# A change to a kernel

A Trainium2 kernel in Tile for eight cores. Each change is traced through the code before it is run; then its result is given, and at the end why.

## The inputs

From the reference program:

~~~python
kernel_name = 'mk_xattn_ffn_d1_seqx_r4_d0751e'
~~~

The reference program's inputs, by name, type and shape, before any split over the cores:

~~~text
x: bfloat16 [16, 256, 256]
ctx_1024: bfloat16 [16, 256, 256]
L0_ffn_gate_w: bfloat16 [8, 256]
L0_ffn_gate_b: bfloat16 [8]
L0_ffn_w1: bfloat16 [8, 1024, 256]
L0_ffn_b1: bfloat16 [8, 1024]
L0_ffn_w2: bfloat16 [8, 256, 1024]
L0_ffn_b2: bfloat16 [8, 256]
~~~

## The kernel

This version passes the check below.

~~~python
import math
import concourse.bass as bass
from concourse import mybir
from concourse.kernels.custom_comms.operand import get_peer_info
from concourse.libnrt import ArmIdentity, PhysicalAddress
bf = mybir.dt.bfloat16
f32 = mybir.dt.float32
f16 = mybir.dt.float16
i32 = mybir.dt.int32
u32 = mybir.dt.uint32
A = mybir.AluOpType
AF = mybir.ActivationFunctionType
AX = mybir.AxisListType
ET = mybir.EngineType
GROUPS = [list(range(8))]
MASK = -1.0e18
EPS = 1e-5
C = 32
ES = 128
XCENG = "VVVV"
RELU = "SSSSSSSS SSSSSSSS SSSSSSSS SSSSSSSS".split()
ORDER = """
PZ:0 PM: PZ:2 PZ:3 PZ:1 PMf: LNa:1 LNa:0 LNb:1 LNb:0 XC:1 XC:0 GCa: QK:0,3 QK:0,1 VT:3 GCb: QK:0,0 GCd: QKs:0,3 QK:0,2
LNs:0 QK:1,1 LNa:2 GCt: QKs:0,2 VT:2 QK:1,3 GCc: VT:1 QKs:0,1 QK:1,2 LNs:1 QKs:1,3 LNb:2 VT:0 MX:0 LNs:2 QK:1,0 EXp:0
XC:2 QKs:1,2 QK:2,3 EXs:0 QKs:1,1 AV:0,1 AV:0,0 WT1p:0 AV:0,2 WT2p:1 AV:0,3 WT1s:0 QK:2,1 DNa:0 AVs:0,3 QK:2,0 WT2s:1
MX:1 AVs:0,2 QK:2,2 AVs:0,0 DNp:0 LNa:3 AVs:0,1 DNb:0 WBp: EXp:1 X1a:0 WT2p:0 WBs: EXs:1 LNb:3 X1b:0 WT1p:1 AV:1,1 XC:3
BNa:0 R1t:0 QK:3,2 QKs:2,3 R1c:0 BNb:0 AV:1,3 QK:3,1 R1l:0 RS:0 AV:1,2 WT1s:1 AVs:1,3 R2a:0 Z:0 QK:3,0 AVs:1,2 AV:1,0
LNs:3 R2b:0 DNa:1 AVs:1,1 WT2s:0 R2c:0 AVs:1,0 DNp:1 R2d:0 QKs:2,2 DNb:1 R2e:0 X1a:1 RK:0 QKs:2,1 R2f:0 X1b:1 R2g:0 MX:2
R1t:1 R2h:0 R2i:0 R1c:1 QK:3,3 DP:0 PTm:0 R1l:1 DPc:0 BNa:1 EXp:2 QKs:3,3 BNb:1 NPC: EXs:2 DS:0 RS:1 QKs:3,2 AV:2,1
AV:2,2 PTs:0 QKs:3,1 R2a:1 AV:2,0 R2b:1 L1:0,0 R2c:1 MX:3 Z:1 L1:0,1 RL:0,0 R2d:1 AV:2,3 L1:0,2 RL:0,1 EXp:3 L1:0,3
RL:0,2 R2e:1 DNa:2 L1:0,4 PTc:0 EXs:3 RK:1 AVs:2,3 RL:0,4 R2f:1 R2g:1 L1:0,5 R2h:1 AV:3,1 AVs:2,2 AV:3,3 RL:0,5 DP:1
RL:0,3 AV:3,2 AVs:2,1 DPc:1 L1:0,6 DNa:3 DNp:2 AVs:2,0 RL:0,6 L1:0,7 DNb:2 R2i:1 DS:1 DNp:3 AVs:3,3 RL:0,7 DNb:3 X1a:2
PTm:1 AV:3,0 AVs:3,1 PTs:1 X1b:2 AVs:3,2 PTc:1 AVs:3,0 BNa:2 R1t:2 X1a:3 L1:1,0 R1c:2 L1:1,1 X1b:3 RL:1,0 R1l:2 BNb:2
BNa:3 RS:2 R1t:3 BNb:3 L1:1,2 RS:3 L2:0,0 R2a:2 Z:2 R2b:2 R1c:3 R2c:2 RL:1,2 R2d:2 R2e:2 RL:1,1 L1:1,3 Z:3 YC:0,0 RK:2
R1l:3 RL:1,3 R2f:2 R2g:2 L1:1,4 R2h:2 L1:1,5 R2a:3 RL:1,4 DP:2 R2b:3 RL:1,5 R2c:3 R2i:2 L1:1,6 R2d:3 R2e:3 L1:1,7 RL:1,6
RK:3 L2:0,1 DPc:2 R2f:3 FBa: R2g:3 RL:1,7 R2h:3 DS:2 R2i:3 PTm:2 DP:3 YC:0,1 PTs:2 FBb: L2:1,1 DPc:3 FBc: RT:0 PTc:2
L1:2,0 YC:1,1 PTm:3 L1:2,1 DS:3 PTs:3 FB: L1:2,2 PTc:3 RL:2,1 CB:0 RL:2,0 L1:2,3 CBv:0 RL:2,2 L1:2,4 GA:0 L2:1,0 RL:2,4
RL:2,3 L1:2,5 YC:1,0 L1:2,6 RL:2,5 L1:2,7 RT:1 RL:2,6 L1:3,0 RL:2,7 L1:3,1 RL:3,0 L1:3,2 RL:3,1 CB:1 RL:3,2 L1:3,3 CBv:1
L1:3,4 L1:3,5 GA:1 L2:2,0 RL:3,5 RL:3,4 RL:3,3 L1:3,6 YC:2,0 L1:3,7 RL:3,6 L2:2,1 RL:3,7 L2:3,1 YC:2,1 RT:2 L2:3,0
YC:3,1 YC:3,0 CB:2 RT:3 CBv:2 GA:2 CB:3 CBv:3 GA:3
"""
PHYS = {ArmIdentity(k, n=128).logical: k for k in range(128)}
def eight(mask, rank):
    bits = [b for b in range(16) if mask >> b & 1]
    bits = bits[-8:] if rank % 2 else bits[:8]
    return sum(1 << b for b in bits)
def input_shard_spec():
    s = ("core_a", "core_b", "hbm")
    return {"x": (None, s, None), "ctx_1024": (None, s, None)}
def kernel(tc, ins, outs):
    nc = tc.nc
    with (
        tc.sbuf_pool(name="cst", bufs=1) as cst,
        tc.sbuf_pool(name="wk", bufs=4) as wk,
        tc.psum_pool(name="pa", bufs=2) as pa,
        tc.psum_pool(name="pm", bufs=1) as pm,
        tc.psum_pool(name="pf", bufs=3) as pf,
        tc.psum_pool(name="py", bufs=2) as py,
    ):
        rcv = [cst.tile([128, 8, 2, C], bf, name=f"rcv{t}") for t in range(4)]
        yR = [cst.tile([128, 2, 256], bf, name=f"yR{t}") for t in range(4)]
        ev = [cst.tile([128, 8, 256], bf, name=f"ev{t}") for t in range(4)]
        shared = [t[:] for t in rcv + yR + ev]
        with (
            tc.collective(replica_groups=GROUPS, shared_outs=shared, sems=12) as cc,
            tc.manual_schedule(engines={ET.PE, ET.DVE, ET.Activation, ET.Pool, ET.SP}),
        ):
            body(tc, nc, ins, outs, cst, wk, pa, pm, pf, py, cc, rcv, yR, ev)
def body(tc, nc, ins, outs, cst, wk, pa, pm, pf, py, cc, rcv, yR, ev):
    V, G, S, T, Y = nc.vector, nc.gpsimd, nc.scalar, nc.tensor, nc.sync
    x_d = ins["x"].rearrange("b u d -> (b u) d").rearrange("(p j) d -> p j d", p=128)
    c_d = ins["ctx_1024"].rearrange("b u d -> (b u) d").rearrange("(p j) d -> p j d", p=128)
    x2_d = ins["x"].rearrange("b (u j) d -> u b j d", j=4)
    w1_d, w2_d, b1_d, b2_d = (ins["L0_ffn_" + n] for n in ("w1", "w2", "b1", "b2"))
    gw_d, gb_d = ins["L0_ffn_gate_w"], ins["L0_ffn_gate_b"]
    out_d = outs[0].rearrange("b (r u j) d -> j u b r d", r=8, j=4)
    nc.scalar.preload_act_table_set("natural_log_exp_and_others")
    xs = cst.tile([128, 4, 256], bf, name="xs")
    cs = cst.tile([128, 4, 256], bf, name="cs")
    gw_n = cst.tile([8, 256], bf, name="gw_n")
    gb_b = cst.tile([128, 8], bf, name="gb_b")
    Y.dma_start(out=xs[:, 0:2], in_=x_d[:, 0:2])
    S.dma_start(out=cs[:, 0:2], in_=c_d[:, 0:2])
    Y.dma_start(out=gw_n[:], in_=gw_d[:, :])
    Y.dma_start(out=xs[:, 2:4], in_=x_d[:, 2:4])
    S.dma_start(out=cs[:, 2:4], in_=c_d[:, 2:4])
    Y.dma_start(out=gb_b[:], in_=gb_d[:].unsqueeze(0).to_broadcast([128, 8]))
    W1n = cst.tile([128, 8, 256], bf, name="W1n")
    W2n = cst.tile([128, 2, 1024], bf, name="W2n")
    b1n = cst.tile([8, 128], bf, name="b1n")
    b2n = cst.tile([128, 256], bf, name="b2n")
    pid = nc.partition_id(engines=(ET.SP, ET.Activation))
    Y.dma_start(out=W1n[:], in_=w1_d[bass.ds(pid, 1), :, :].rearrange("a (c p) d -> p (a c) d", p=128))
    Y.dma_start(out=W2n[:], in_=w2_d[bass.ds(pid, 1), :, :].rearrange("a (c p) d -> p (a c) d", p=128))
    Y.dma_start(out=b1n[:], in_=b1_d[bass.ds(pid, 1), :].rearrange("a (c p) -> (a c) p", p=128))
    Y.dma_start(out=b2n[:], in_=b2_d[bass.ds(pid, 1), :].to_broadcast([128, 256]))
    xp = cst.tile([128, 4, 256], bf, name="xp2")
    for u in range(8):
        Y.dma_start(out=xp[16 * u:16 * u + 16], in_=x2_d[u])
    idb = cst.tile([128, 128], bf, name="idb")
    msk = cst.tile([128, 16, 16], bf, name="msk")
    ones_b = cst.tile([128, 128], bf, name="ones_b")
    tri = cst.tile([128, 128], bf, name="tri")
    idh = cst.tile([128, 128], f16, name="idh")
    idf = cst.tile([128, 128], f32, name="idf")
    io8 = cst.tile([128, 8], f32, name="io8")
    ioS = cst.tile([128, 8, C], f16, name="ioS")
    eC = cst.tile([1, 8], bf, name="eC")
    zb = cst.tile([128, 512], bf, name="zb")
    epsc = cst.tile([128, 2], f32, name="epsc")
    pi = cst.tile([128, 2], i32, name="pi")
    pf_ = cst.tile([128, 2], f32, name="pf_")
    npc = cst.tile([128, 1], f32, name="npc")
    thr = cst.tile([128, 8], f32, name="thr")
    jra = cst.tile([128, 4, 8], f32, name="jra")
    ovo = cst.tile([128, 4, 8], bf, name="ovo")
    fbi = cst.tile([1, 9], i32, name="fbi")
    gb = cst.tile([128, 8], f32, name="gb")
    V.memset(epsc[:, 0:1], EPS)
    V.memset(epsc[:, 1:2], math.log(0.25))
    V.memset(zb[:], 0.0)
    V.memset(ones_b[:], 1.0)
    V.memset(msk[:], 0.0)
    G.affine_select(out=idb[:], in_=ones_b[:], pattern=[[-1, 128]], compare_op=A.is_equal, fill=0.0,
                    base=0, channel_multiplier=1)
    G.affine_select(out=msk[:], in_=msk[:], pattern=[[1, 16], [-1, 16]], compare_op=A.is_ge, fill=MASK,
                    base=0, channel_multiplier=0)
    G.affine_select(out=tri[:], in_=ones_b[:], pattern=[[1, 128]], compare_op=A.is_ge, fill=0.0,
                    base=0, channel_multiplier=-1)
    G.iota(io8[:], [[1, 8]], base=0, channel_multiplier=0, allow_small_or_imprecise_dtypes=True)
    G.iota(eC[:], [[ES, 8]], base=0, channel_multiplier=0, allow_small_or_imprecise_dtypes=True)
    G.iota(thr[:], [[ES, 8]], base=C, channel_multiplier=0, allow_small_or_imprecise_dtypes=True)
    G.iota(pi[:, 0:1], [[1, 1]], base=0, channel_multiplier=1)
    G.iota(ioS[:], [[ES, 8], [1, C]], base=1, channel_multiplier=0, allow_small_or_imprecise_dtypes=True)
    V.tensor_copy(out=idf[:], in_=idb[:])
    V.tensor_copy(out=idh[:], in_=idb[:])
    prm = cst.tile([128, 128], bf, name="prm")
    prf = cst.tile([128, 128], f32, name="prf")
    def PM():
        S.copy(out=prm[:].rearrange("p (u b) -> p u b", u=8), in_=idb[:].rearrange("p (b u) -> p u b", u=8))
    def PMf():
        S.copy(out=prf[:], in_=prm[:])
    small = pm.tile([128, 512], f32, name="small")
    def warm(n):
        w = pf.tile([128, 512], f32, tag="f", name="warm")
        for _ in range(n):
            T.matmul(w[:], idb[:], zb[:], start=True, stop=True)
    gT = cst.tile([128, 2, 8], f32, name="gT")
    gwf = cst.tile([8, 256], f32, name="gwf")
    gsum = cst.tile([8, 2], f32, name="gsum")
    gwc = cst.tile([8, 256], f32, name="gwc")
    def GCa():
        S.activation(out=gwf[:], in_=gw_n[:], func=AF.Identity, accum_out=gsum[:, 0:1])
    def GCb():
        S.mul(gsum[:, 1:2], gsum[:, 0:1], -1.0 / 256)
    def GCd():
        S.activation(out=gwc[:], in_=gwf[:], func=AF.Identity, bias=gsum[:, 1:2])
    def GCt():
        for dc in range(2):
            T.transpose(small[:, 480 + dc * 8:488 + dc * 8], gwc[:, dc * 128:dc * 128 + 128], idf[0:8, 0:8])
    def GCc():
        S.copy(out=gT[:].rearrange("p a b -> p (a b)"), in_=small[:, 480:496])
    def NPC():
        V.tensor_scalar(out=pi[:, 1:2], in0=pi[:, 0:1], scalar1=4, scalar2=None, op0=A.arith_shift_right)
        V.tensor_copy(out=pf_[:], in_=pi[:])
        V.tensor_scalar(out=npc[:], in0=pf_[:, 1:2], scalar1=float(16 - ES), scalar2=pf_[:, 0:1], op0=A.mult, op1=A.subtract)
        V.tensor_scalar(out=npc[:], in0=npc[:], scalar1=-1.0, scalar2=None, op0=A.add)
    vt = cst.tile([128, 4, 16, 16], bf, name="vt")
    xc = cst.tile([128, 4, 256], bf, name="xc")
    QB = [(4 * b, 4 * b + 4, 4 * b + 4) for b in range(4)]
    XCE = [{"V": V, "G": G}[c] for c in XCENG]
    class H:
        pass
    st = [H() for _ in range(4)]
    def new(t, name, shape, dt):
        a = wk.tile(shape, dt, tag=name, name=name)
        setattr(st[t], name, a)
        return a
    def LNa(t):
        V.bn_stats(out=new(t, "bs", [128, 6], f32)[:], in_=xs[:, t, :])
    def LNb(t):
        V.bn_aggr(out=new(t, "mv", [128, 2], f32)[:], in_=st[t].bs[:])
    def XC(t):
        XCE[t].tensor_scalar(out=xc[:, t], in0=xs[:, t], scalar1=st[t].mv[:, 0:1], scalar2=None, op0=A.subtract)
    def LNs(t):
        lv = new(t, "lv", [128, 1], f32)
        rq = new(t, "rq", [128, 1], f32)
        S.activation(out=lv[:], in_=st[t].mv[:, 1:2], func=AF.Ln, bias=epsc[:, 0:1])
        S.activation(out=rq[:], in_=lv[:], func=AF.Exp, scale=-0.5, bias=epsc[:, 1:2])
    def VT(t):
        S.copy(out=vt[:, t].rearrange("p d k -> p k d"), in_=cs[:, t, :].rearrange("p (k d) -> p k d", d=16))
    pq01 = [cst.tile([128, 8, 8, 16], bf, name=f"pq01_{t}") for t in range(4)]
    def PZ(t):
        V.memset(pq01[t][:, 0:4, 4:8, :], 0.0)
    def QK(t, b):
        q0, q1, nk = QB[b]
        p = new(t, f"pq{b}", [128, 4, nk, 16], bf)[:] if b > 1 else pq01[t][:, q0:q1, 0:nk, :]
        qv = xc[:, t, :].rearrange("p (q d) -> p q d", d=16)
        kv = cs[:, t, :].rearrange("p (k d) -> p k d", d=16)
        (G if b == 1 else V).tensor_tensor(
            out=p, in0=qv[:, q0:q1, :].unsqueeze(2).to_broadcast([128, 4, nk, 16]),
            in1=kv[:, 0:nk, :].unsqueeze(1).to_broadcast([128, 4, nk, 16]), op=A.mult)
    def pqt(t, b):
        return pq01[t] if b == 1 else getattr(st[t], f"pq{b}")
    def PQ(t, b):
        n = {1: [128, 8, 8, 8], 2: [128, 4, 12, 8], 3: [128, 4, 16, 8]}[b]
        p = pqt(t, b)
        V.tensor_tensor(out=new(t, f"pr{b}", n, bf)[:], in0=p[:, :, :, 0:8], in1=p[:, :, :, 8:16], op=A.add)
    def QKs(t, b):
        q0, q1, nk = QB[b] if b > 1 else (0, 8, 8)
        if b == 3:
            st[t].sp = pa.tile([128, 512], f32, tag="a", name="sp")[:, 0:256]
            T.matmul(st[t].sp, idb[:], msk[:].rearrange("p q k -> p (q k)"), start=True, stop=True)
        sv = st[t].sp.rearrange("p (q k) -> p q k", k=16)
        half = hasattr(st[t], f"pr{b}")
        src, n = (getattr(st[t], f"pr{b}"), 8) if half else (pqt(t, b), 16)
        for d in range(n):
            T.matmul(sv[:, q0:q1, 0:nk], idb[:], src[:, :, :, d], start=False, stop=d == n - 1, skip_group_check=True)
    def MX(t):
        ngm = new(t, "ngm", [128, 16], bf)
        V.tensor_reduce(out=ngm[:], in_=st[t].sp.rearrange("p (q k) -> p q k", k=16), axis=AX.X, op=A.max, negate=True)
    def EXp(t):
        T.matmul(st[t].sp.rearrange("p (q k) -> p q k", k=16), idb[:], st[t].ngm[:].unsqueeze(2).to_broadcast([128, 16, 16]),
                 start=False, stop=True, skip_group_check=True)
    def EXs(t):
        E = new(t, "E", [128, 16, 16], bf)
        S.activation(out=E[:].rearrange("p q k -> p (q k)"), in_=st[t].sp, func=AF.Exp, scale=st[t].rq[:])
    def DNa(t):
        V.tensor_reduce(out=new(t, "dn", [128, 16], f32)[:], in_=st[t].E[:], axis=AX.X, op=A.add)
    def DNp(t):
        T.matmul(small[:, 160 + 16 * t:176 + 16 * t], prf[:], st[t].dn[:], start=True, stop=True)
    def DNb(t):
        V.reciprocal(out=new(t, "ri", [128, 16], f32)[:], in_=small[:, 160 + 16 * t:176 + 16 * t])
    def AV(t, b):
        q0, q1, nk = QB[b]
        p = new(t, f"pv{b}", [128, 4, 16, nk], bf)
        (G if b == 1 else V).tensor_tensor(
            out=p[:], in0=st[t].E[:, q0:q1, 0:nk].unsqueeze(2).to_broadcast([128, 4, 16, nk]),
            in1=vt[:, t, :, 0:nk].unsqueeze(1).to_broadcast([128, 4, 16, nk]), op=A.mult)
    def PV(t, b):
        q0, q1, nk = QB[b]
        p = getattr(st[t], f"pv{b}")
        V.tensor_tensor(out=new(t, f"ps{b}", [128, 4, 16, nk // 2], bf)[:], in0=p[:, :, :, 0:nk // 2], in1=p[:, :, :, nk // 2:nk], op=A.add)
    def AVs(t, b):
        q0, q1, nk = QB[b]
        half = hasattr(st[t], f"ps{b}")
        src, nk = (getattr(st[t], f"ps{b}"), nk // 2) if half else (getattr(st[t], f"pv{b}"), nk)
        if b == 3:
            st[t].op = pa.tile([128, 512], f32, tag="a", name="op")[:, 0:256]
        ov = st[t].op.rearrange("p (q d) -> p q d", d=16)
        for k in range(nk):
            T.matmul(ov[:, q0:q1, :], prm[:], src[:, :, :, k], start=b == 3 and k == 0, stop=k == nk - 1,
                     skip_group_check=True)
    x1 = [cst.tile([128, 256], f32, name=f"x1_{t}") for t in range(4)]
    def X1a(t):
        on = new(t, "on", [128, 256], f32)
        V.tensor_tensor(out=on[:].rearrange("p (q d) -> p q d", d=16), in0=st[t].op.rearrange("p (q d) -> p q d", d=16),
                        in1=st[t].ri[:].unsqueeze(2).to_broadcast([128, 16, 16]), op=A.mult)
    def X1b(t):
        V.tensor_tensor(out=x1[t][:], in0=st[t].on[:], in1=xp[:, t], op=A.add)
    def R1t(t):
        st[t].xt = pf.tile([128, 512], f32, tag="f", name="xt")
        for dc in range(2):
            T.transpose(st[t].xt[:, dc * 128:dc * 128 + 128], x1[t][:, dc * 128:dc * 128 + 128], idf[:])
    def R1c(t):
        x1T = new(t, "x1T", [128, 2, 128], f32)
        S.copy(out=x1T[:].rearrange("p a b -> p (a b)"), in_=st[t].xt[:, 0:256])
    def R1l(t):
        for dc in range(2):
            T.matmul(small[:, 64 + 8 * t:72 + 8 * t], st[t].x1T[:, dc, :], gT[:, dc, :], start=dc == 0, stop=dc == 1)
    def BNa(t):
        V.bn_stats(out=new(t, "bs2", [128, 6], f32)[:], in_=x1[t][:])
    def BNb(t):
        V.bn_aggr(out=new(t, "mv2", [128, 2], f32)[:], in_=st[t].bs2[:])
    def RS(t):
        lv = new(t, "lv2", [128, 1], f32)
        r = new(t, "r2", [128, 1], f32)
        S.activation(out=lv[:], in_=st[t].mv2[:, 1:2], func=AF.Ln, bias=epsc[:, 0:1])
        S.activation(out=r[:], in_=lv[:], func=AF.Exp, scale=-0.5)
    def R2a(t):
        V.scalar_tensor_tensor(out=new(t, "l1", [128, 8], f32)[:], in0=small[:, 64 + 8 * t:72 + 8 * t], scalar=st[t].r2[:], in1=gb[:],
                               op0=A.mult, op1=A.add)
    def R2b(t):
        V.max(out=new(t, "mx", [128, 8], f32)[:], in_=st[t].l1[:])
    def R2c(t):
        V.max_index(out=new(t, "ix", [128, 8], u32)[:], in_max=st[t].mx[:], in_values=st[t].l1[:])
    def R2d(t):
        V.tensor_copy(out=new(t, "ixf", [128, 1], f32)[:], in_=st[t].ix[:, 0:1])
    def R2e(t):
        V.tensor_scalar(out=new(t, "oh", [128, 8], bf)[:], in0=io8[:], scalar1=st[t].ixf[:], scalar2=None, op0=A.is_equal)
    def RK(t):
        rk = small[:, 96 + 8 * t:104 + 8 * t]
        T.matmul(rk, ones_b[0:1, :], eC[:], start=True, stop=True)
        T.matmul(rk, tri[:], st[t].oh[:], start=False, stop=True, skip_group_check=True)
    def R2f(t):
        V.tensor_tensor(out=jra[:, t, :], in0=small[:, 96 + 8 * t:104 + 8 * t], in1=st[t].oh[:], op=A.mult)
    def R2g(t):
        V.tensor_reduce(out=new(t, "sl", [128, 1], f32)[:], in_=jra[:, t, :], axis=AX.X, op=A.add)
    def R2h(t):
        V.tensor_scalar(out=new(t, "pmx", [128, 8 * C], bf)[:], in0=ioS[:].rearrange("p e c -> p (e c)"), scalar1=st[t].sl[:],
                        scalar2=None, op0=A.is_equal)
    def R2i(t):
        V.tensor_copy(out=new(t, "s16", [128, 1], f16)[:], in_=st[t].sl[:])
    def Z(t):
        z = new(t, "z", [128, 256], bf)
        G.tensor_scalar(out=z[:], in0=x1[t][:], scalar1=st[t].mv2[:, 0:1], scalar2=st[t].r2[:], op0=A.subtract, op1=A.mult)
    def DP(t):
        st[t].xp = pf.tile([128, 512], f32, tag="f", name="xp")
        for dc in range(2):
            T.matmul(st[t].xp[:, dc * 256:dc * 256 + 256], st[t].z[:, dc * 128:dc * 128 + 128], st[t].pmx[:], start=True, stop=True)
    def DPc(t):
        snd = new(t, "snd", [128, 8, 2, C], bf)
        S.copy(out=snd[:].rearrange("p e a c -> p a e c"), in_=st[t].xp[:].rearrange("p (a e c) -> p a e c", a=2, c=C))
    def DS(t):
        inc = cc.remote_dma_broadcast_einops(rcv[t][:].rearrange("p r a c -> p r (a c)"), st[t].snd[:].rearrange("p s a c -> p s (a c)"),
                                             remote_sem=cc.sems[t], rearrange="R p S f -> S p R f")
        cc.wait_inc(cc.sems[t], inc, acquire=[rcv[t][:]])
    PT = [cst.tile([128, 2, 128], bf, name=f"PT{t}") for t in range(4)]
    def PTm(t):
        st[t].sr = pf.tile([128, 512], f32, tag="f", name="sr")
        T.matmul(st[t].sr[:, 0:128], st[t].s16[:].to_broadcast([128, 128]), idh[:], start=True, stop=True)
    def PTs(t):
        S.activation(out=new(t, "srw", [128, 128], f16)[:], in_=st[t].sr[:, 0:128], func=AF.Identity, bias=npc[:, 0:1])
    def PTc(t):
        for b in range(2):
            G.tensor_scalar(out=PT[t][:, b, :], in0=st[t].srw[:], scalar1=16.0 * b, scalar2=None, op0=A.is_equal)
    def FBa():
        V.tensor_tensor(out=ovo[:], in0=jra[:], in1=thr[:].unsqueeze(1).to_broadcast([128, 4, 8]), op=A.is_gt)
    def FBb():
        T.matmul(small[0:1, 128:160], ones_b[:, 0:1], ovo[:].rearrange("p t e -> p (t e)"), start=True, stop=True)
    def FBc():
        with nc.allow_low_precision(reason="a count up to 512"):
            V.tensor_reduce(out=fbi[:, 0:8], in_=small[0:1, 128:160].rearrange("p (t e) -> p e t", e=8), axis=AX.X, op=A.add)
            V.tensor_reduce(out=fbi[:, 8:9], in_=small[0:1, 128:160], axis=AX.X, op=A.add)
    zT = cst.tile([128, 2, 512], bf, name="fzT")
    uT = cst.tile([128, 2, 1024], bf, name="fuT")
    vT = cst.tile([128, 8, 256], bf, name="fvT")
    fhT = cst.tile([128, 8, 512], bf, name="fhT")
    cT = cst.tile([128, 8], f32, name="fcT")
    b2e = cst.tile([128, 256], bf, name="fb2")
    fy = cst.tile([128, 256], f32, name="fy")
    fof = cst.tile([128, 4], f32, name="fof")
    fW1 = cst.tile([128, 8, 256], bf, name="fW1")
    fW2 = cst.tile([128, 2, 1024], bf, name="fW2")
    fb1 = cst.tile([8, 128], bf, name="fb1")
    def FB():
        eng = (ET.PE, ET.Activation, ET.DVE, ET.SP, ET.Pool)
        n = nc.values_load(fbi[0:1, 8:9], engines=eng, min_val=0, max_val=512)
        with tc.If(n > 0):
            p = small
            for dc in range(2):
                for t in range(4):
                    T.matmul(p[:, t * 128:t * 128 + 128], st[t].z[:, dc * 128:dc * 128 + 128], idb[:], start=True, stop=True)
                S.copy(out=zT[:, dc, :], in_=p[:])
            with tc.For_i(0, 8, 1) as e:
                ne = nc.values_load(fbi[0:1, bass.ds(e, 1)], engines=eng, min_val=0, max_val=512)
                with tc.If(ne > 0):
                    Y.dma_start(out=fW1[:], in_=w1_d[bass.ds(e, 1), :, :].rearrange("a (c p) d -> p (a c) d", p=128))
                    Y.dma_start(out=fW2[:], in_=w2_d[bass.ds(e, 1), :, :].rearrange("a (c p) d -> p (a c) d", p=128))
                    Y.dma_start(out=fb1[:], in_=b1_d[bass.ds(e, 1), :].rearrange("a (c p) -> (a c) p", p=128))
                    Y.dma_start(out=b2e[:], in_=b2_d[bass.ds(e, 1), :].to_broadcast([128, 256]))
                    T.matmul(p[:, 0:8], fb1[:], idb[0:8, 0:8], start=True, stop=True)
                    S.copy(out=cT[:], in_=p[:, 0:8])
                    for dc in range(2):
                        for g in range(2):
                            for hc in range(4):
                                T.matmul(p[:, hc * 128:hc * 128 + 128], fW1[:, 4 * g + hc, dc * 128:dc * 128 + 128], idb[:], start=True, stop=True)
                            S.copy(out=uT[:, dc, 512 * g:512 * g + 512], in_=p[:])
                    for g in range(4):
                        for hc in range(2):
                            for dc in range(2):
                                k = 2 * g + hc
                                T.matmul(p[:, (2 * hc + dc) * 128:(2 * hc + dc) * 128 + 128], fW2[:, dc, k * 128:k * 128 + 128], idb[:], start=True, stop=True)
                        S.copy(out=vT[:, 2 * g:2 * g + 2, :].rearrange("p a b -> p (a b)"), in_=p[:])
                    for hc in range(8):
                        for dc in range(2):
                            T.matmul(p[:], uT[:, dc, hc * 128:hc * 128 + 128], zT[:, dc, :], start=dc == 0, stop=dc == 1)
                        S.activation(out=fhT[:, hc, :], in_=p[:], func=AF.Relu, bias=cT[:, hc:hc + 1])
                    V.tensor_copy(out=fof[:].unsqueeze(2), in_=ovo[:, :, bass.ds(e, 1)])
                    for t in range(4):
                        for hc in range(8):
                            T.matmul(p[:, 0:256], fhT[:, hc, t * 128:t * 128 + 128], vT[:, hc, :], start=hc == 0, stop=hc == 7)
                        V.tensor_tensor(out=fy[:], in0=p[:, 0:256], in1=b2e[:], op=A.add)
                        V.scalar_tensor_tensor(out=x1[t][:], in0=fy[:], scalar=fof[:, t:t + 1], in1=x1[t][:], op0=A.mult, op1=A.add)
    w1T = cst.tile([128, 2, 1024], bf, name="w1T")
    w2T = cst.tile([128, 8, 256], bf, name="w2T")
    b1T = cst.tile([128, 8], f32, name="b1T")
    pws = {}
    def WT1p(dc):
        pw = pws["1", dc] = pf.tile([128, 8, 128], bf, tag="f", name="pw")
        for hc in range(8):
            T.transpose(pw[:, hc, :], W1n[:, hc, dc * 128:dc * 128 + 128], idb[:])
    def WT1s(dc):
        S.copy(out=w1T[:, dc, :], in_=pws["1", dc][:].rearrange("p a b -> p (a b)"))
    def WT2p(q):
        pw = pws["2", q] = pf.tile([128, 4, 2, 128], bf, tag="f", name="pw2")
        for hc in range(4):
            for dc in range(2):
                T.transpose(pw[:, hc, dc, :], W2n[:, dc, (4 * q + hc) * 128:(4 * q + hc) * 128 + 128], idb[:])
    def WT2s(q):
        S.copy(out=w2T[:, 4 * q:4 * q + 4, :].rearrange("p a b -> p (a b)"), in_=pws["2", q][:].rearrange("p a b c -> p (a b c)"))
    def WBp():
        pws["b"] = pf.tile([128, 1024], bf, tag="f", name="pb")
        T.transpose(pws["b"][:, 0:8], b1n[:], idb[0:8, 0:8])
    def WBs():
        S.copy(out=b1T[:], in_=pws["b"][:, 0:8])
    def L1(t, hc):
        hp = st[t].__dict__.setdefault("hp", {})
        hp[hc] = pf.tile([128, 512], f32, tag="f", name="hp")[:, 0:256]
        for dc in range(2):
            mv = rcv[t][:, :, dc, :].rearrange("p r (b c) -> p b r c", c=16)
            T.matmul(hp[hc], w1T[:, dc, hc * 128:hc * 128 + 128], mv, start=dc == 0, stop=dc == 1)
    def RL(t, hc):
        if not hasattr(st[t], "hT"):
            new(t, "hT", [128, 8, 256], bf)
        hT, hp = st[t].hT, st[t].hp[hc]
        if RELU[t][hc] == "S":
            S.activation(out=hT[:, hc, :], in_=hp, func=AF.Relu, bias=b1T[:, hc:hc + 1])
        else:
            V.tensor_scalar(out=hT[:, hc, :], in0=hp, scalar1=b1T[:, hc:hc + 1], scalar2=0.0, op0=A.add, op1=A.max)
    def L2(t, b):
        yp = st[t].__dict__.setdefault("yp", {})
        yp[b] = py.tile([128, 512], f32, tag="y", name="yp")[:, 0:256]
        for hc in range(8):
            T.matmul(yp[b], st[t].hT[:, hc, b * 128:b * 128 + 128], w2T[:, hc, :], start=hc == 0, stop=hc == 7)
    def YC(t, b):
        if not hasattr(st[t], "yS"):
            new(t, "yS", [128, 2, 256], bf)
        V.tensor_tensor(out=st[t].yS[:, b, :], in0=st[t].yp[b], in1=b2n[:], op=A.add)
    def RT(t):
        sem = cc.sems[4 + t]
        inc = cc.remote_dma_broadcast_einops(yR[t][:], st[t].yS[:], remote_sem=sem, rearrange="R (S c) b f -> S (R c) b f")
        cc.wait_inc(sem, inc, acquire=[yR[t][:]])
    def CB(t):
        fp = st[t].fp = py.tile([128, 512], f32, tag="y", name="fp")[:, 0:256]
        for b in range(2):
            T.matmul(fp, PT[t][:, b, :], yR[t][:, b, :], start=b == 0, stop=b == 1)
    def CBv(t):
        V.tensor_tensor(out=new(t, "mine", [128, 256], bf)[:], in0=st[t].fp, in1=x1[t][:], op=A.add)
    def GA(t):
        sem = cc.sems[8 + t]
        for arm in tc.SwitchCoreId([ET.Pool], n=128):
            rank = arm.logical % 8
            dst = PhysicalAddress.from_phys(PHYS[arm.logical - rank])
            info = get_peer_info(arm.pa, dst)
            cc.remote_dma(ev[t][:, rank, :], st[t].mine[:], remote_sem=sem, pid=info.peer_pid,
                          routing_id=info.peer_routing_id, dma_engine_mask=eight(info.peer_dma_mask, rank))
            if rank == 0:
                cc.wait_inc(sem, 64, acquire=[ev[t][:]])
    def OUT():
        with tc.If(pid == 0):
            for t in range(4):
                for u in range(8):
                    (S if t > 1 and u % 2 else Y).dma_start(out=out_d[t, u], in_=ev[t][16 * u:16 * u + 16])
    fns = dict(locals())
    warm(7)
    G.tensor_copy(out=gb[:], in_=gb_b[:])
    for name in ORDER.split():
        fn, args = name.split(":")
        fns[fn](*map(int, filter(None, args.split(","))))
    OUT()
~~~

## The check

Each version is built for the chip and then run in the instruction-level simulator with its race detector on. The run must end, and the outputs must be finite and agree with the reference within bounds. A version can fail by a data race, a semaphore race, a deadlock, NaN or inf, wrong values, a read of memory that it has not written, or a refusal by the build. The simulator fills memory that was never written with NaN and refuses most reads of bytes that still belong to an earlier tile. Tile gives a tile its slot at its first write; tiles of one tag take their slots in the order in which the code first writes them, while other ready work may be reordered; a deadlock over slots is found when the kernel is built.

## Change 1, to the kernel above

~~~diff
--- before.py
+++ after.py
@@ -450,8 +450,7 @@
     def OUT():
         with tc.If(pid == 0):
             for t in range(4):
-                for u in range(8):
-                    (S if t > 1 and u % 2 else Y).dma_start(out=out_d[t, u], in_=ev[t][16 * u:16 * u + 16])
+                Y.dma_start(out=out_d[t].rearrange("u b r d -> u (b r) d"), in_=ev[t][:])
     fns = dict(locals())
     warm(7)
     G.tensor_copy(out=gb[:], in_=gb_b[:])
~~~

### Trace

1. The only hunk is in `OUT()`. For each t, eight `dma_start`s of `ev[t][16 * u:16 * u + 16]` into `out_d[t, u]`, partly on the Activation queue, become one SP DMA of `ev[t][:]` into `out_d[t].rearrange("u b r d -> u (b r) d")`. It touches the four `ev` tiles, the output in DRAM and the SP and Activation queues. No pool tag, PSUM bank or `cc.sems` entry changes.

2. Shapes. `x_d` places the core's (b u) rows as 128 partitions by 4, so a core has 512 rows. The old slice `ev[t][16u:16u+16]` is [16, 8, 256] against `out_d[t, u]` with dims b, r, d, so b = 16, r = 8, d = 256. With u = 8 and j = 4 the output is [16, 256, 256].

3. Is `(b r)` a legal merge without a copy? In `"b (r u j) d -> j u b r d"` the element strides are d 1, j 256, u 1024, r 8192, b 65536. Eight r steps make 8 × 8192 = 65536, exactly the b stride. So b and r merge to one dim of 128 with step 8192, and `out_d[t]` becomes [8, 128, 256] with steps 1024, 8192, 1.

4. Does the element order agree? The destination is walked u, then b, then r, then d. The source is walked partition, r, d, with partition 16u + b in the old lines.
 - First element: partition 0, r 0 goes to u 0, b 0, r 0 at offset 0 + 256t.
 - Middle: partition 37, r 3 is flat row 37·8 + 3 = 299. On the destination, 299 = 2·128 + 43, so u 2 and (b r) 43, which is b 5, r 3. The old code put partition 37 = 16·2 + 5 at u 2, b 5: equal.
 - Last: row 1023 is u 7, (b r) 127, which is b 15, r 7, from partition 127.
 Both sides hold 262144 elements, and every element lands where the old loop put it.

5. The two access patterns have different dims: [8, 128, 256] against [128, 8, 256]. Does a DMA need equal shapes? In the Trainium skill's DMA page, the engine count comes from each side's slowest dim separately, and runs whose two sides' dims are split differently are reported as completing. So the machine moves runs in flat order. Whether the builder compares shapes rather than element counts is not stated by the skill, and no printed line decides it. This remains the open point.

6. How is the transfer divided? The slowest dims are 8 on the destination and 128 on the source. The largest k of at most 16 dividing both is 8. Each engine takes one u of the destination, 128 rows, and 16 partitions of the source, 16·8 = 128 rows: the shares match. The runs are 256 elements each, 1024 in all, and 128 data descriptors per engine per side is far below 65,535.

7. SBUF-side legality. `ev[t][:]` has dim 0 stepping one row over 128 partitions, and its later dims stay inside the row of 2048 elements. No later dim steps partitions. The multi-dim stepping is on the DRAM side, which is free. No destination element is named twice, since j = t differs for each t and the u, b, r steps are disjoint.

8. Ordering against the gather. `GA(t)` ends its sequence with `cc.wait_inc(sem, 64, acquire=[ev[t][:]])` on `cc.sems[8 + t]`. The old reads covered 16-partition parts of that same acquired tile; the new read covers exactly the acquired range. The dependency on the acquire is tracked for the SP reader, and all four GAs precede `OUT()` in the traced order.

9. What goes with the removed Activation DMAs? They read `ev[2]` and `ev[3]` only and no later instruction used their result. `pid` was made for `engines=(ET.SP, ET.Activation)`, and SP, the remaining issuer, is in that set. An `If` with no Activation work in it leaves no wait unmet in the printed lines.

10. Weighing. Values, bounds, order and descriptor counts are consistent. The riskiest access is the differently shaped pair; the flat-order equality in step 4 and the equal shares in step 6 close it for the data. A shape comparison in the builder could refuse it, and no printed line shows one. The forecast is that the version passes, with a build refusal as the main alternative.

Verdict before the run: it passes the check (chance of passing: 64 in 100).

### Result

The version passed the check.

## Why change 1 passed

A near version read memory that it had not written, or went out of bounds:

~~~text
concourse.bass_interp.WorkerFailure: Worker process crashed during simulation: 1 (exit code 1)
Worker 1 raised ValueError: ev0_120: access pattern [[32768, 8], [256, 128], [1, 256]] at element offset 0, with 2-byte elements, spans bytes [0, 65536) of each partition, counted from the tensor's first byte there, but the tensor's bytes there are [0, 4096). On trn2 a run past the end does not wrap into the next partition: it lands on whatever is allocated after the tensor in the same one. Keep the access inside the tensor, or allocate one tensor that covers the whole range
~~~

From that version to this one:

~~~diff
--- before.py
+++ after.py
@@ -451,5 +451,5 @@
         with tc.If(pid == 0):
             for t in range(4):
-                Y.dma_start(out=out_d[t], in_=ev[t][:].rearrange("(u b) r d -> u b r d", u=8))
+                Y.dma_start(out=out_d[t].rearrange("u b r d -> u (b r) d"), in_=ev[t][:])
     fns = dict(locals())
     warm(7)
~~~

The place that could most easily break is the SBUF side of the merged DMA. The old loop split the 128 partitions as 16·u + b, one 16-partition slice at a time. One DMA has to express that split on one side.

The near version put it on the source: `ev[t][:].rearrange("(u b) r d -> u b r d", u=8)`. The message prints the resulting pattern, `[[32768, 8], [256, 128], [1, 256]]`. Its dim 0 steps 32768 elements, which is 16 rows of 2048, and its second dim runs 128 × 256 elements, 65536 bytes, where the tensor has 4096 bytes per partition. The message states the rule: a run past the end does not wrap into the next partition. The SBUF and DMA pages of the Trainium skill say the same.

This version leaves the source as plain `ev[t][:]`, 128 partitions of 8 × 256 elements or 4096 bytes, and regroups the DRAM side with `out_d[t].rearrange("u b r d -> u (b r) d")`. There b steps 65536 elements and r 8192, and 8 × 8192 = 65536, so the merge is exact. Flat order matches the old loop: partition 16u + b, then r, then d. The build and run took the unequal shapes [8, 128, 256] and [128, 8, 256]. `cc.wait_inc(sem, 64, acquire=[ev[t][:]])` orders the read after the gather.

On a chip. No chip run of this version is shown, and a pass in the simulator leaves that open.

The trace in hindsight. The forecast was right. Steps 3, 4 and 7 decided it: the merge at stride 65536, the element order, and a source whose later dims stay inside a 2048-element row. Step 5 left open whether the builder compares shapes; the pass settles that this pair is accepted by build and simulator.

Step 5 is false where it says that "runs whose two sides' dims are split differently are reported as completing": the DMA page names such runs only among those that timed out over its descriptor limit, so the flat order rests on this pass in the simulator and not on that page. Step 8 holds: the eight old slices together covered the same 128 partitions as the new read. The share of 128 rows per engine in step 6 recounts correctly (8 × 128 = 1024), though no run printed k.

To carry over. When several partition-sliced DMAs are merged into one, keep the SBUF operand's partitions in dim 0 alone and regroup on the DRAM side, then check that the merged DRAM strides nest and that flat element order is unchanged.
